# A change to a kernel

A Trainium2 kernel in raw Bass. Each change is traced through the code before it is run; then its result is given, and at the end why.

## The inputs

The reference program's inputs, by name, type and shape:

~~~text
L0_attn_hidden_states: float32 [1, 2048, 512]
L0_attn_q_w: float32 [512, 512]
L0_attn_q_b: float32 [512]
L0_attn_k_w: float32 [512, 512]
L0_attn_k_b: float32 [512]
L0_attn_v_w: float32 [512, 512]
L0_attn_v_b: float32 [512]
L0_attn_o_w: float32 [512, 512]
L0_attn_o_b: float32 [512]
L0_ffn_sw1: float32 [256, 512]
L0_ffn_swg: float32 [256, 512]
L0_ffn_sw2: float32 [512, 256]
L0_ffn_rw1: float32 [16, 256, 128]
L0_ffn_rwg: float32 [16, 256, 128]
L0_ffn_rw2: float32 [16, 128, 256]
L0_ffn_Wg: float32 [16, 512]
L0_ffn_Wdown: float32 [128, 512]
L0_ffn_Wup: float32 [512, 128]
L0_ffn_biases: float32 [16]
L1_attn_w_qkv: float32 [512, 1536]
L1_attn_w_out: float32 [512, 512]
L1_attn_q_gamma: float32 [32]
L1_attn_k_gamma: float32 [32]
L1_ffn_w_router: float32 [512]
L1_ffn_wq: float32 [512, 2048]
L1_ffn_bq: float32 [2048]
L1_ffn_wk: float32 [512, 1024]
L1_ffn_bk: float32 [1024]
L1_ffn_wv: float32 [512, 1024]
L1_ffn_bv: float32 [1024]
L1_ffn_wo: float32 [2048, 512]
L1_ffn_w_gate: float32 [512, 2048]
L1_ffn_w_up: float32 [512, 2048]
L1_ffn_w_down: float32 [2048, 512]
L1_ffn_ln1_w: float32 [512]
L1_ffn_ln2_w: float32 [512]
~~~

## The kernel

This version passes the check below. Parts that the changes do not touch are left out, as marked.

~~~python
from contextlib import ExitStack
import numpy as np
import concourse.bass as bass
from concourse import mybir
P = 128
F32 = mybir.dt.float32
F32R = mybir.dt.float32r
BF16 = mybir.dt.bfloat16
U32 = mybir.dt.uint32
I32 = mybir.dt.int32
ALU = mybir.AluOpType
ACT = mybir.ActivationFunctionType
AX = mybir.AxisListType.X
T = 2048
D = 512
NT = T // P
NC = D // P
TB = 512
NB = T // TB
BT = TB // P
BANK = 512
# ... lines 22 to 28 left out
SEL = T // 8
NS = SEL // P
NHQ, NHK, HDF = 16, 8, 128
INTER = 2048
def raw(ap):
    return ap.bitcast(F32)
# ... lines 35 to 57 left out
    def sb(self, name, shape, dt=F32):
        return self.stack.enter_context(self.nc.sbuf_tensor(self.tag + name, shape, dt))
# ... lines 60 to 63 left out
def stage_constants(nc, G, first_loads):
    zeroed, made, blocks = G.sem("const_zeroed"), G.sem("const_made"), G.sem("const_blocks")
    with nc.Block() as block:
# ... lines 67 to 70 left out
        def _(pool):
# ... lines 72 to 76 left out
            pool.affine_select(out=G.ident[:, :], in_=G.ident[:, :], compare_op=ALU.not_equal, fill=1.0,
                               base=0, pattern=[[-1, P]], channel_multiplier=1).then_inc(made, 1)
            pool.affine_select(out=G.upper[:, :], in_=G.upper[:, :], compare_op=ALU.is_ge, fill=NEG,
                               base=0, pattern=[[1, P]], channel_multiplier=-1).then_inc(made, 1)
            pool.affine_select(out=G.lower[:, :], in_=G.lower[:, :], compare_op=ALU.is_ge, fill=NEG,
                               base=0, pattern=[[-1, P]], channel_multiplier=1).then_inc(made, 1)
            pool.affine_select(out=G.strict[:, :], in_=G.strict[:, :], compare_op=ALU.is_gt, fill=0.0,
                               base=0, pattern=[[1, P]], channel_multiplier=-1).then_inc(made, 1)
# ... lines 85 to 96 left out
class SplitWeights:
    def __init__(self, G, M, tag, jobs, cols=1024, ring=2, stage=None, first=0, held=0):
        self.ring, self.first, self.held = ring, first, held
# ... lines 100 to 110 left out
    def at(self, n):
        return self.stage[:, (n + self.first) % self.ring, 0:self.pieces[n][0].shape[1]]
    def load(self, queue, first=0, end=None):
        for n in range(first, len(self.pieces) if end is None else end):
# ... lines 115 to 119 left out
    def high(self, act, first=0, end=None):
        for n in range(first, len(self.pieces) if end is None else end):
# ... lines 122 to 125 left out
    def low(self, dve, first=0, end=None):
        for n in range(first, len(self.pieces) if end is None else end):
            hi, lo = self.pieces[n][:2]
            dve.wait_ge(self.w_hi, n + 1)
            dve.tensor_tensor(lo, self.at(n), raw(hi), ALU.subtract).then_inc(self.w_lo, 1)
# ... lines 131 to 136 left out
def stage_keys(nc, G, I, S, weights):
# ... lines 138 to 149 left out
    G.wt_out = G.sem("kv_wtout")
    RING = 4
# ... lines 152 to 156 left out
    with ExitStack() as stack:
        M = Memory(nc, stack, "kv_")
# ... lines 159 to 201 left out
            def transposes(t):
                pe.wait_ge(xn_ready, t + 1)
                if t >= 2:
                    pe.wait_ge(lo_ready, t - 1)
                for c in range(NC):
                    last = pe.transpose(pss[XT[t % 2]][:, c * P:(c + 1) * P],
                                        xn[:, t % RING, c * P:(c + 1) * P], G.ident[:, :])
                last.then_inc(xt_ready, 1)
# ... lines 210 to 339 left out
        def _(dve):
# ... lines 341 to 357 left out
            def low(t):
                dve.wait_ge(hi_ready, t + 1)
                cols = slice(t * P, (t + 1) * P)
                dve.tensor_tensor(xTl[:, :, cols], turned(t), raw(xTh[:, :, cols]), ALU.subtract).then_inc(lo_ready, 1)
# ... lines 362 to 430 left out
        G.sum_of = sum_of
# ... lines 432 to 439 left out
def stage_experts(nc, G, I, S):
# ... lines 441 to 444 left out
    sums = G.sem("ex_sums")
    U = 2 * NB
    W = 2 * HID + 2 * LAT
    RING = 4
    LATE = 3
    with ExitStack() as stack:
        M = Memory(nc, stack, "ex_")
# ... lines 452 to 462 left out
        G.acc = acc
# ... lines 464 to 486 left out
        def _(pe):
# ... lines 488 to 496 left out
            def gates(i, k):
# ... lines 498 to 503 left out
                if isinstance(i, int) and i == 0 and k == 0:
                    pe.wait_ge(sums, 1)
# ... lines 506 to 512 left out
            def downs(i, k, first, last):
# ... lines 514 to 517 left out
                mm3(pe, acc[b][:, :], [(w(par, 2 * HID + half * P), (hh[:, s, :], hl[:, s, :]))],
                    start=first and 0 <= k < U and half == 0, stop=last and k >= U and half == 1,
# ... lines 520 to 522 left out
            def body(i, first, last):
                for k in range(2 * U):
# ... lines 525 to 527 left out
                    if not (first and k < LATE):
                        downs(i, k - LATE, first, last)
# ... lines 530 to 533 left out
        def _(act):
# ... lines 535 to 558 left out
            def body(i, first, last):
# ... lines 560 to 569 left out
        def _(pool):
            def split(i, e):
                n = i * 2 + e
                pool.wait_ge(w_hi, n + 1)
                pool.tensor_tensor(wl[:, e % 2, :], ws[:, e % 2, :], raw(wh[:, e % 2, :]), ALU.subtract).then_inc(w_lo, 1)
            def low(i, k):
# ... lines 576 to 578 left out
                pool.tensor_tensor(hl[:, k % RING, :], h[:, k % RING, :], raw(hh[:, k % RING, :]), ALU.subtract
                                   ).then_inc(hl_done, 1)
            split(0, 0)
            def body(i, first, last):
# ... lines 583 to 588 left out
        def _(dve):
# ... lines 590 to 594 left out
            last.then_inc(sums, 1)
            for b in range(NB):
                cols = slice(b * TB, (b + 1) * TB)
                dve.wait_ge(xl_hi, b + 1)
                dve.tensor_tensor(xll[:, cols], acc[b][:, :], raw(xlh[:, cols]), ALU.subtract).then_inc(xl_lo, 1)
# ... lines 600 to 616 left out
            def body(i, first, last):
# ... lines 618 to 624 left out
def stage_attend0(nc, G, I):
    q_mm, e_done, r_done, qp_done, z_mm, zi_done, zs_mm, at_done, link, b_in = (
        G.sem("at_" + n) for n in ("q_mm", "e", "r", "qp", "z_mm", "zi", "zs_mm", "at", "link", "b_in"))
    n_done, nqb_done, sums_made, pair_done, second_done = (G.sem("at_" + n) for n in ("n", "nqb", "sums", "pair", "second"))
    turned, kv_hi, kv_lo, m_mm, m_hi, m_lo = (G.sem("at_" + n) for n in ("turned", "kv_hi", "kv_lo", "m_mm", "m_hi", "m_lo"))
    G.u_mm = G.sem("o0_u_mm")
    acc_hi, acc_lo = G.sem("at_acc_hi"), G.sem("at_acc_lo")
    with ExitStack() as stack:
        M = Memory(nc, stack, "at_")
        qh, ql = G.wqh, G.wql
        oh, ol = M.sb("oh", [P, NC * D], F32R), M.sb("ol", [P, NC * D], F32R)
# ... lines 636 to 642 stand in the diff
        kvTh, kvTl = M.sb("kvTh", [P, NC, P], F32R), M.sb("kvTl", [P, NC, P], F32R)
        pair32, pairsel = M.sb("pair32", [P, NC, P]), M.sb("pairsel", [P, NC, P], F32R)
        second4, second = M.sb("second4", [P, NC]), M.sb("second", [P, 1])
        ks64 = M.sb("ks64", [P, NC, 2 * HD])
        zi = M.sb("zi", [P, TB])
        zh, zz = M.sb("zh", [P, TB], F32R), M.sb("zz", [P, 2, TB], F32R)
# ... lines 649 to 661 left out
        def _(pe):
# ... lines 663 to 673 left out
            def sums(b):
                wait(pe, zi_done, b - 1)
                if b == TURN - 6:
                    pe.wait_ge(kv_lo, 1)
                for g in range(NC):
                    n = b * NC + g
                    pe.wait_ge(qp_done, n + 1)
                    if n == 0:
                        pe.wait_ge(sums_made, 5)
                    last = pe.matmul(G.ps[6 + b % 2][(g % 2) * 2 * HD:(g % 2 + 1) * 2 * HD, :], ks64[:, g, :], G.X[:, n, :],
                                     start=g < 2, stop=g >= 2)
                last.then_inc(z_mm, 1)
# ... lines 686 to 697 left out
            def folded(g):
                if g == 0:
                    pe.wait_ge(acc_lo, NB)
                    weights.ready(pe, 0)
                    pe.wait_ge(kv_lo, 1)
                wait(pe, m_lo, g - 1)
                mm3(pe, G.ps[2 + g % 2][:, :], [((kvTh[:, g, :], kvTl[:, g, :]), (oh[:, chunk(g)], ol[:, chunk(g)]))]
                    ).then_inc(m_mm, 1)
            def spread(b, g):
                n = b * NC + g
                if b < NB - 1:
                    wait(pe, at_done, n - 1)
                elif g >= 2:
                    pe.wait_ge(at_done, n - 3)
                if n == 0:
                    pe.wait_ge(acc_lo, 2)
                    pe.wait_ge(pair_done, 4)
                if g == 0:
                    pe.wait_ge(zi_done, b + 1)
                pe.matmul(spread_bank(n), pairsel[:, g, :], zz[:, b % 2, :], start=True, stop=True).then_inc(zs_mm, 1)
# ... lines 718 to 721 left out
            for b in range(NB - 1):
                for g in range(NC):
                    queries(b + 1, g)
                    if b >= 1:
                        spread(b - 1, g)
                    if g == 0:
                        sums(b)
            folded(0)
            folded(1)
            spread(NB - 2, 0)
# ... lines 732 to 749 stand in the diff
                act.activation(G.acch[:, b * TB:(b + 1) * TB], G.acc[b][:, :], ACT.Copy).then_inc(acc_hi, 1)
            act.wait_ge(b_in, 16)
            act.mul(nqb[:, :], qb[:, :], -1.0).then_inc(nqb_done, 1)
            act.wait_ge(nqb_done, 1)
            def features(b):
                for g in range(NC):
# ... lines 756 to 766 left out
            for b in range(NB - 1):
                features(b + 1)
                weights.high(act, cuts[b], cuts[b + 1])
# ... lines 770 to 774 left out
        def _(pool):
# ... lines 776 to 778 left out
            sums = G.ksb[:, :, :].rearrange("p (a b) j -> p a b j", b=2)
            for a in range(2):
                for m in (0, HD // 2):
                    pool.tensor_copy(twos[:, a, :, m + 4 * a:m + 4 * a + 4], sums[:, a, :, :]).then_inc(sums_made, 1)
# ... lines 783 to 785 left out
            for m in range(2):
                pool.wait_ge(pair_done, m + 1)
                pool.affine_select(out=pairs, in_=pairs, compare_op=ALU.not_equal, fill=1.0, base=16 * m,
                                   pattern=[[P // HD, 2], [2 * HD, 2], [1, P // HD], [0, HD]], channel_multiplier=-1).then_inc(pair_done, 1)
                pool.wait_ge(second_done, m + 1)
                pool.affine_select(out=second4[:, :], in_=second4[:, :], compare_op=ALU.is_ge, fill=0.0,
                                   base=(-16, 31)[m], pattern=[[(-HD, HD)[m], NC]], channel_multiplier=(1, -1)[m]
# ... lines 793 to 796 left out
        def _(dve):
            chain = Chain(dve, link)
            for b in range(NB):
                cols = slice(b * TB, (b + 1) * TB)
                dve.wait_ge(acc_hi, b + 1)
                dve.tensor_tensor(G.accl[:, cols], G.acc[b][:, :], raw(G.acch[:, cols]), ALU.subtract).then_inc(acc_lo, 1)
# ... lines 803 to 807 left out
            def inverses(b):
                dve.wait_ge(z_mm, b + 1)
                wait(dve, zs_mm, (b - 1) * NC)
                chain.done(dve.tensor_scalar_add(zi[:, :], G.ps[6 + b % 2], RMS_EPS))
                chain.done(dve.reciprocal(zi[:, :], zi[:, :]))
                chain.done(dve.tensor_copy(zh[:, :], zi[:, :]))
                if b == 0:
                    dve.wait_ge(second_done, 3)
                    chain.done(dve.reduce_sum(second[:, :], second4[:, :], axis=AX))
                dve.scalar_tensor_tensor(zz[:, b % 2, :], raw(zh[:, :]), second[:, :], zi[:, :], ALU.mult, ALU.add
                                         ).then_inc(zi_done, 1)
            def weighed(b, g):
                n = b * NC + g
                dve.wait_ge(zs_mm, n + 1)
                dve.tensor_tensor(G.X[:, n, :], spread_bank(n), G.X[:, n, :], ALU.mult).then_inc(at_done, 1)
            def folded(g):
                dve.wait_ge(m_hi, g + 1)
                dve.tensor_tensor(ql[:, chunk(g)], G.ps[2 + g % 2][:, :], raw(qh[:, chunk(g)]), ALU.subtract).then_inc(m_lo, 1)
            for g in range(NC):
                feature(0, g)
            dve.wait_ge(kv_hi, 1)
            dve.tensor_tensor(kvTl[:, :, :], G.ps[TURN].rearrange("p (g n) -> p g n", g=NC), raw(kvTh[:, :, :]), ALU.subtract
# ... lines 830 to 850 stand in the diff
    names = ("r", "t", "h", "hh", "hl", "ath", "atl", "o_mm", "x1")
    r_done, t_done, h_done, hh_done, hl_done, ath_done, atl_done, o_mm, x1_done = (G.sem("o0_" + n) for n in names)
    u_mm = G.u_mm
    x_in = [G.sem(f"o0_x_in{n}") for n in range(2)]
    xb_done, b_in, q_mm, kh_done, kl_done = (G.sem("o0_" + n) for n in ("xb", "b_in", "q_mm", "kh", "kl"))
    k_in = [G.sem(f"o0_k_in{c}") for c in range(NC)]
    kp_high, kp_low = G.sem("o0_kp_high"), G.sem("o0_kp_low")
# ... lines 858 to 861 left out
    RING = 4
    xn_stored = [G.sem(f"b_xn_stored{n}") for n in range(RING)]
    with ExitStack() as stack:
        M = Memory(nc, stack, "o0_")
# ... lines 866 to 881 left out
        xn, wr, weighed = M.sb("xn", [P, RING, D]), M.sb("wr", [P, D]), M.sb("weighed", [P, D], BF16)
# ... lines 883 to 947 left out
        def _(pool):
# ... lines 949 to 964 left out
            for c in range(POOLED):
# ... lines 966 to 970 left out
                pool.tensor_tensor(G.accl[:, part], src, raw(G.acch[:, part]), ALU.subtract).then_inc(kp_low, 1)
# ... lines 972 to 1000 left out
            def transposes(t):
                pe.wait_ge(xn_ready, t + 1)
                if t < 2:
                    pe.wait_ge(h_done, 3)
                wait(pe, lo_ready, t - 1)
                for c in range(NC):
                    last = pe.transpose(G.ps[6 + t % 2][:, c * P:(c + 1) * P], xn[:, t % RING, c * P:(c + 1) * P],
                                        G.ident[:, :])
                last.then_inc(xt_ready, 1)
# ... lines 1010 to 1102 left out
        def _(dve):
# ... lines 1104 to 1108 left out
            def lows(n):
                b, half = n // 2, n % 2
                dve.wait_ge(hh_done, n + 1)
                dve.tensor_tensor(hsl[:, b % 2, half, :], r[n % 2], raw(hsh[:, b % 2, half, :]), ALU.subtract
                                  ).then_inc(hl_done, 1)
            def attended(b, groups):
                for g in groups:
                    dve.wait_ge(ath_done, b * NC + g + 1)
                    hi, lo = split(b, g)
                    dve.tensor_tensor(lo, G.X[:, b * NC + g, :], raw(hi), ALU.subtract).then_inc(atl_done, 1)
# ... lines 1119 to 1137 left out
            def low(t):
                dve.wait_ge(hi_ready, t + 1)
                cols = slice(t * P, (t + 1) * P)
                dve.tensor_tensor(G.xTl[:, :, cols], G.ps[6 + t % 2].rearrange("p (c n) -> p c n", c=NC),
                                  raw(G.xTh[:, :, cols]), ALU.subtract).then_inc(lo_ready, 1)
            def key_low(c):
                dve.wait_ge(kh_done, c - POOLED + 1)
                part = slice(c * D, (c + 1) * D)
                dve.tensor_tensor(G.accl[:, part], G.stage[:, (PIECES + c) % NC, :], raw(G.acch[:, part]), ALU.subtract
                                  ).then_inc(kl_done, 1)
            def score(t):
# ... lines 1149 to 1152 left out
                dve.scalar_tensor_tensor(weighed[:, :], xn[:, t % RING, :], 1.0, wr[:, :], ALU.mult, ALU.mult,
# ... lines 1154 to 1187 left out
def stage_qkv(nc, G, I, S):
# ... lines 1189 to 1193 left out
    qk_out, v_out = ([G.lasting_sem(f"qkv_{n}{k}") for k in range(2)] for n in ("qk_out", "v_out"))
    G.qk_out, G.v_out = qk_out, v_out
    G.maxima_sems = [G.lasting_sem("l1_" + n) for n in ("a_mm", "a_red", "nm", "mh", "m", "mr_mm", "mr_sb")]
    a_mm, a_red, nm_done, mh_done, m_done, mr_mm, mr_sb = G.maxima_sems
# ... lines 1198 to 1201 left out
    G.MADE = 2 * (NT - 1 - BEGIN) + 1
# ... lines 1203 to 1205 left out
    with ExitStack() as stack:
        M = Memory(nc, stack, "qkv_")
# ... lines 1208 to 1224 left out
        def last_values(queue):
            queue.dma_start(S.v[:, :, NT - 1, :].rearrange("r p n -> p r n"),
                            vbuf[NT - 1].rearrange("p (r h) n -> p r (h n)", h=2)).then_inc(v_out[(NT - 1) % 2], 16)
        def store_heads(queue, t, k):
            for part, turned in enumerate((yh, yl)):
                queue.dma_start(S.qk[k, part, :, t * P:(t + 1) * P].rearrange("(g p) t -> p g t", p=P),
                                raw(turned[:, t % 2, k, :, :])).then_inc(qk_out[t % 2], 16)
        G.last_heads, G.last_values = store_heads, last_values
# ... lines 1233 to 1235 left out
        def _(sp):
            def first_pair(b):
                for k in range(2):
                    sp.wait_ge(qk_out[k], 64 * (2 * b + 2))
                cols = slice(b * TB, (b + 1) * TB)
                for dst, which in ((G.q0, 0), (G.k0, 1)):
                    for n, part in enumerate((0, which, 1 - which)):
                        sp.dma_start(raw(dst[n * HD:(n + 1) * HD, :, cols]),
                                     S.qk[which, part, 0:2 * HD, cols].rearrange("(h d) t -> d h t", h=2)
                                     ).then_inc(first_in, 16)
            def store_values(t):
                sp.wait_ge(v_sb, t + 1)
                sp.dma_start(S.v[:, :, t, :].rearrange("r p n -> p r n"),
                             vbuf[t].rearrange("p (r h) n -> p r (h n)", h=2)).then_inc(v_out[t % 2], 16)
# ... lines 1250 to 1268 left out
        def _(pe):
# ... lines 1270 to 1275 left out
            def transposes(t):
                for k in range(2):
                    pe.wait_ge(y_done, 2 * t + k + 1)
                    wait(pe, hl_done, 2 * (t - 1) + k + 1)
                    if t == 0 and k == 1:
                        pe.wait_ge(score_sb, 1)
                    for g in range(NC):
                        last = pe.transpose(G.ps[6 + k][:, g * P:(g + 1) * P], y[:, k, g * P:(g + 1) * P], G.ident[:, :])
                    last.then_inc(yt_mm, 1)
# ... lines 1285 to 1292 left out
            def maximum(n):
                u, kind, h = sequence[n][:3]
                bank = G.ps[MAXIMA]
                if kind == "chunk":
# ... lines 1297 to 1301 left out
                    wait(pe, a_red, n)
# ... lines 1303 to 1305 left out
                else:
                    pe.wait_ge(a_red, n)
# ... lines 1308 to 1328 left out
            values(0)
            queries(2)
            keys(2)
            transposes(0)
            values(1)
            transposes(1)
            for t in range(3, NT):
# ... lines 1336 to 1343 stand in the diff
            transposes(NT - 1)
            values(NT - 1)
        @block.scalar
        def _(act):
            def high(t):
                for k in range(2):
                    act.wait_ge(yt_mm, 2 * t + k + 1)
                    if t >= 2:
                        act.wait_ge(qk_out[t % 2], 64 * (t // 2))
# ... lines 1353 to 1366 left out
            def value(t):
# ... lines 1368 to 1370 left out
                elif t >= 2:
                    act.wait_ge(v_out[t % 2], 16 * (t // 2))
# ... lines 1373 to 1409 left out
        def _(pool):
            pool.memset(vs[:, :, :, HD:2 * HD], 1.0).then_inc(ones_done, 1)
            for t in range(NT):
# ... lines 1413 to 1419 left out
                if t == NT // 2:
                    pool.wait_ge(y_done, 2 * (t + 1))
                    pool.memset(raw(G.k0[3 * HD:3 * HD + 2, :, :]), 1.0).then_inc(ones_done, 1)
# ... lines 1423 to 1425 left out
        def _(dve):
            chain = Chain(dve, link)
            def low(t):
                for k in range(2):
                    dve.wait_ge(hh_done, 2 * t + k + 1)
                    dve.tensor_tensor(yl[:, t % 2, k, :, :], G.ps[6 + k].rearrange("p (g n) -> p g n", g=NC),
                                      raw(yh[:, t % 2, k, :, :]), ALU.subtract).then_inc(hl_done, 1)
# ... lines 1433 to 1437 left out
            def inverses(t):
                dve.wait_ge(sd_done, t + 1)
                wait(dve, y_done, 2 * (t - 1))
                dve.reciprocal(rs[:, t % 2, :, :], sd[:, :, :]).then_inc(rs_done, 1)
# ... lines 1442 to 1456 left out
            def value_low(c):
                part = slice(c * D, (c + 1) * D)
                dve.wait_ge(vwh_done, c + 1)
                dve.tensor_tensor(G.wqh[:, part], G.vraw[:, c, :], raw(G.wql[:, part]), ALU.subtract).then_inc(vwl_done, 1)
            def reduce(n):
# ... lines 1462 to 1467 left out
                if k1 == u * BT + m + 1:
                    dve.memset(G.carry[:, n % 4, :], 0.0)
                    dve.tensor_tensor_reduce(G.stage[:, n % 4, 0:width], G.ps[MAXIMA][:, 0:width], mask[:, BANK - width:BANK],
                                             1.0, NEG, ALU.add, ALU.max, G.mx[:, h, m, c:c + 1]).then_inc(a_red, 1)
                else:
                    dve.reduce_max(G.mx[:, h, m, c:c + 1], G.ps[MAXIMA][:, 0:width], axis=AX).then_inc(a_red, 1)
                if n + 1 == plans[0].chunks:
                    negate()
            def negate():
                dve.wait_ge(a_red, plans[0].chunks)
# ... lines 1478 to 1483 left out
                dve.tensor_tensor(rows[:, :, :, 1:2], G.nm[:, :, :].unsqueeze(3), raw(rows[:, :, :, 0:1]),
# ... lines 1485 to 1502 left out
            inverses(0)
            turned(0, 1)
            for t in range(1, NT):
# ... lines 1506 to 1511 left out
                inverses(t)
# ... lines 1513 to 1515 left out
class Plan:
    def __init__(self, b):
# ... lines 1518 to 1522 left out
        for qt in range(q0, q1):
            first = max(0, qt - back)
            count = qt - first + 1
            pieces = max(-(-count // BT), 2 if count == BT else 1)
            cuts = [first + count * k // pieces for k in range(pieces + 1)]
            self.maxima.append((qt, list(zip(cuts, cuts[1:]))))
        self.chunks = 2 * sum(len(c) for _, c in self.maxima)
        self.back = back
def maxima_order(plans):
    sequence, late = [], []
    for u in range(2 * NB):
        chunks = [(u, "chunk", h, m, c, k0, k1) for h in range(2)
                  for m, (qt, cuts) in enumerate(plans[u % NB].maxima) for c, (k0, k1) in enumerate(cuts)]
# ... lines 1536 to 1546 left out
def stage_attend1(nc, G, I, S):
    K3 = 3 * HD
    KM = K3 + 2
# ... lines 1550 to 1557 left out
    a_mm, a_red, nm_done, mh_done, m_done, mr_mm, mr_sb = G.maxima_sems
# ... lines 1559 to 1562 left out
    w_in, w_hi, w_lo, on, ohi = (G.sem("l1_" + n) for n in ("w_in", "w_hi", "w_lo", "on", "ohi"))
    first_in, far_ones, v_first = G.sem("l1_first_in"), G.sem("l1_far_ones"), G.sem("l1_v_first")
    cut_done = G.sem("l1_cut")
    sr_in, iota_done, se_link, sel_done, pos_mm, oh_done, pick_mm = (G.sem("se_" + n) for n in (
        "sr_in", "iota", "link", "sel", "pos_mm", "oh", "pick_mm"))
    PR = 4
    LEAD = 37
    PLACES, PICKS = 4, 8
    MB = 3
# ... lines 1572 to 1577 stand in the diff
        wraw = nc.alloc_sbuf_tensor_at("l1_wraw", [P, NC, D], F32, offset=v0_at)
        pt = nc.alloc_sbuf_tensor_at("l1_pt", [P, PR, 2, TB], F32, offset=G.qw_at)
        ob = M.sb("ob", [P, 2, TB])
        dn = M.sb("dn", [P, 2 * H0 * TB // P])
# ... lines 1582 to 1592 stand in the diff
            par, b = (u // NB) % 2, u % NB
            pair = i * 2 + u // NB
            return par, b, pair * KEYS + keys_before[b], pair * CHUNKS + chunks_before[b], pair * NB + b
        @block.sync
        def _(sp):
            def load(pair, par, early):
                if not early:
                    sp.wait_ge(av_mm, (pair - 1) * KEYS)
                rows = bass.ds(pair * 2 * HD, 2 * HD)
                for dst, which, sem in ((q, 0, q_in[par]), (k, 1, k_in[par])):
                    for n, part in enumerate((0, which, 1 - which)):
                        sp.dma_start(raw(dst[par][n * HD:(n + 1) * HD, :, :]),
# ... lines 1605 to 1618 left out
            for n in range(2):
                sp.wait_ge(G.v_out[n], 16 * NT // 4)
# ... lines 1621 to 1625 left out
            for n in range(2):
                sp.wait_ge(G.v_out[n], 16 * NT // 2)
            sp.dma_start(v[0][:, NT // 2:NT, :, :], S.v[0, :, NT // 2:NT, :].rearrange("p t (h n) -> p t h n", h=2)
                         ).then_inc(v_in[0], 16)
            for n in range(2):
                sp.wait_ge(G.qk_out[n], 64 * NT // 2)
            cols = slice((NB - 1) * TB, T)
            for dst, which in ((q, 0), (k, 1)):
                for n, part in enumerate((0, which, 1 - which)):
                    sp.dma_start(raw(dst[0][n * HD:(n + 1) * HD, :, cols]),
# ... lines 1636 to 1640 left out
            def body(i, first, last):
# ... lines 1642 to 1687 left out
        SEQ = len(sequence)
        assert SEQ % MB == 0
        chunks_upto = [sum(e[1] == "chunk" for e in sequence[:n + 1]) for n in range(SEQ)]
        rows_upto = [n + 1 - c for n, c in enumerate(chunks_upto)]
        def released(i, n):
            if n < MB:
# ... lines 1694 to 1696 left out
            if sequence[n - MB][1] == "chunk":
                return a_red, i * 2 * CHUNKS + chunks_upto[n - MB]
            return mr_sb, i * 4 * NB + 2 * rows_upto[n - MB]
# ... lines 1700 to 1703 left out
        def due(i, pos, last):
            def upto(p):
                even = LEAD + round(SEQ * work[p + 1] / work[-1])
                return min(even, 17 + 8 * (p + 1)) if isinstance(i, int) and i == 0 else even
# ... lines 1708 to 1714 left out
        def _(pe):
            def maximum(i, n):
                u, kind, h = sequence[n][:3]
                par, b, _, _, no = unit(i, u)
                bank = G.ps[5 + n % MB]
                before = released(i, n)
                if before:
                    wait(pe, *before)
                if kind == "chunk":
# ... lines 1724 to 1733 left out
                    pe.matmul(out, q[par][0:K3, h, qt * P:(qt + 1) * P], k[par][0:K3, h, k0 * P:k1 * P],
# ... lines 1735 to 1741 left out
            def scores(i, u, j):
# ... lines 1743 to 1746 left out
                if j == 0:
                    pe.wait_ge(mr_sb, 2 * no + 2)
                    if isinstance(i, int) and i == 0 and u == NB:
                        pe.wait_ge(far_ones, 1)
                width = (qz - qa + 1) * P
                slot = step_slot(b, j)
                for h in range(2):
                    bank = G.ps[2 * slot + h]
                    last = pe.matmul(bank[:, 0:width], k[par][0:KM, h, kt * P:(kt + 1) * P],
                                     q[par][0:KM, h, qa * P:(qz + 1) * P], start=True, stop=True)
                last.then_inc(s_mm, 1)
            def places():
                pe.wait_ge(sel_done, 1)
                pe.wait_ge(a_red, PAIRS * CHUNKS)
# ... lines 1761 to 1773 left out
            def values(i, u, j):
# ... lines 1775 to 1781 left out
                if j == 0:
                    wait(pe, o_sb, no)
                    first = par == 0 and isinstance(i, int) and i == 0
                    if b == 0 and first:
                        pe.wait_ge(v_first, 16)
                    elif b == (2 if first else 0):
# ... lines 1788 to 1798 left out
            def body(i, first, last):
                for u in range(2 * NB):
# ... lines 1801 to 1803 left out
                    for j in range(0, steps, 2):
                        events = list(due(i, position(u, j + 1), last))
                        ahead = min(MB, len(events)) if j + 2 < steps else len(events)
# ... lines 1807 to 1814 left out
                                scores(i, u, j + 2 + n)
                            elif not end:
                                scores(i, u + 1, n)
                        for at in events[ahead:]:
                            maximum(*at)
                        values(i, u, j)
                        values(i, u, j + 1)
# ... lines 1822 to 1837 stand in the diff
                at, sign = (0, 1) if cut(b, j) == "diag" else ((qz - qa) * P, -1)
                tile = pt[:, step_part(b, j), :, at:at + P]
                pool.wait_ge(p_done, keys + j + 1)
                wait(pool, cut_done, cuts_upto(i, u, j) - 1)
# ... lines 1842 to 1856 stand in the diff
            act.activation(G.ksb[:, 0, 0:1], G.ident[:, 0:1], ACT.Exp)
            act.wait_ge(kones, 1)
            def exponentials(i, u, j):
                par, b, keys, _, no = unit(i, u)
                kt, qa, qz = plans[b].keys[j]
                n = keys + j
                width = (qz - qa + 1) * P
                slot = step_slot(b, j)
                act.wait_ge(s_mm, n + 1)
                wait(act, av_mm, n - PR + 1)
                act.activation(pt[:, step_part(b, j), :, 0:width],
                               G.banks[:, 2 * slot:2 * slot + 2, 0:width], ACT.Exp, scale=scale).then_inc(p_done, 1)
            def output(i, u):
                par, b, keys, _, no = unit(i, u)
# ... lines 1871 to 1876 stand in the diff
            def rows(i, n):
                u, kind, h = sequence[n][:3]
                if kind == "rows":
                    par, b, _, _, no = unit(i, u)
                    act.wait_ge(mr_mm, no + 1)
                    for h in range(2):
                        act.activation(q[par][K3:KM, h, b * TB:(b + 1) * TB], G.ps[5 + n % MB][h * HD:h * HD + 2, :],
# ... lines 1884 to 1886 left out
            def body(i, first, last):
                for u in range(2 * NB):
                    for j in range(0, len(plans[u % NB].keys), 2):
# ... lines 1890 to 1893 left out
                        if j == 0 and u == 0 and not first:
# ... lines 1895 to 1911 left out
        def _(dve):
# ... lines 1913 to 1917 left out
            def reduce(i, n):
# ... lines 1919 to 1926 left out
                if diag or edge:
                    dve.memset(carry[:, n % 4, :], 0.0)
                    masked = edges[:, BANK + P - width:BANK + P] if diag else edges[:, 0:width]
                    dve.tensor_tensor_reduce(cutoff[:, n % 4, 0:width], G.ps[5 + n % MB][:, 0:width], masked, 1.0, NEG,
                                             ALU.add, ALU.max, mx[:, h, m, c:c + 1]).then_inc(a_red, 1)
                else:
                    dve.reduce_max(mx[:, h, m, c:c + 1], G.ps[5 + n % MB][:, 0:width], axis=AX).then_inc(a_red, 1)
                if chunks_upto[n] == (u // NB) * CHUNKS + chunks_before[u % NB] + plans[u % NB].chunks:
                    negate(i, u)
            def negate(i, u):
                par, b, _, chunks, no = unit(i, u)
                pieces = max(len(c) for _, c in plans[b].maxima)
                dve.wait_ge(a_red, chunks + plans[b].chunks)
# ... lines 1940 to 1945 left out
                dve.tensor_tensor(rows[:, :, :, 1:2], nm[:, :, :].unsqueeze(3), raw(rows[:, :, :, 0:1]),
                                  ALU.subtract).then_inc(m_done, 1)
            tokens = Chain(dve, se_link)
            def segments(t):
                cuts = sorted({*range(0, T + 1, BANK), t * P})
                return list(zip(cuts, cuts[1:]))
            def rank(t, n):
                own, pieces = G.score[:, t:t + 1], segments(t)
                if t == 0 and n == 0:
                    dve.memset(count[:, :, :], 0.0)
                    dve.wait_ge(iota_done, 5)
                    dve.tensor_copy(number[:, :, 0], numi[:, :])
                    dve.tensor_copy(number[:, :, 1], parti[:, :])
                    dve.tensor_copy(onesb[:, :], G.ones[:, :])
                    tokens.done(dve.tensor_copy(order[:, :], ordi[:, :]))
# ... lines 1961 to 1966 left out
                tokens.done(dve.scalar_tensor_tensor(same[:, t % 2, :], sr[:, t * P:(t + 1) * P], own, before[:, :],
                                                     ALU.is_equal, ALU.mult, accum_out=count[:, t, n:n + 1]))
                if t == NT - 1:
                    tokens.done(dve.reduce_sum(rank_of[:, :], count[:, :, :], axis=AX))
                    dve.tensor_scalar(sel[:, :], rank_of[:, :], float(SEL), None, ALU.is_lt).then_inc(sel_done, 1)
                    dve.wait_ge(sel_done, 1)
            def ranked(position, tiles, first, steps):
                todo = [(t, n) for t in tiles for n in range(len(segments(t)) + 1)]
                upto = lambda p: min(len(todo), max(0, -(-len(todo) * (p - first + 1) // steps)))
                for t, n in todo[upto(position - 1):upto(position)]:
                    rank(t, n)
            def onehots():
                dve.wait_ge(pos_mm, 1)
                tokens.done(dve.scalar_tensor_tensor(place[:, :], G.ps[6][:, 0:NT], 1.0, sel[:, :], ALU.add, ALU.mult))
                for t in range(NT):
                    dve.tensor_scalar(onehot[:, t, :], order[:, :], place[:, t:t + 1], None, ALU.is_equal
# ... lines 1983 to 1990 left out
            def body(i, first, last):
                for u in range(2 * NB):
                    for j in range(len(plans[u % NB].keys)):
                        for at in due(i, position(u, j), last) if j % 2 else ():
                            reduce(*at)
                        if first:
# ... lines 1997 to 1999 left out
                        if last and u == 2 * NB - 2 and j % 2 == 0 and j // 2 < NC:
# ... lines 2001 to 2003 left out
                            dve.tensor_tensor(G.out_wl[:, part], wraw[:, c, :], raw(G.out_wh[:, part]), ALU.subtract
# ... lines 2005 to 2008 left out
                    if last and u == 2 * NB - 1:
# ... lines 2010 to 2015 left out
                        for g in range(NC):
                            dve.wait_ge(ohi, g + 1)
                            dve.tensor_tensor(G.out_ol[:, g, :], G.out_o[:, g, :], raw(G.out_oh[:, g, :]), ALU.subtract)
            looped(dve, PAIRS // 2, body)
class Routed:
    ROWS = 4
    def __init__(self, G, M):
# ... lines 2023 to 2026 left out
        self.hT = M.sb("hT", [P, NC, SEL])
# ... lines 2028 to 2065 left out
def stage_output1(nc, G, I, S, R, out):
    ohi, olo, on, o_mm, res, link = (G.sem("o1_" + n) for n in ("hi", "lo", "on", "mm", "res", "link"))
# ... lines 2068 to 2073 left out
    with ExitStack() as stack:
        M = Memory(nc, stack, "o1_")
# ... lines 2076 to 2088 left out
        def _(sp):
# ... lines 2090 to 2092 left out
            def inverses(b):
                if b == 3:
                    sp.wait_ge(on, NC)
                spread_inverses(sp, S, b, z[:, b % 2, :, :], z_in[b - 1])
# ... lines 2097 to 2100 left out
            inverses(1)
# ... lines 2102 to 2114 left out
            inverses(2)
# ... lines 2116 to 2118 left out
            inverses(3)
# ... lines 2120 to 2148 left out
        def _(dve):
# ... lines 2150 to 2156 left out
            def low(b, g):
                dve.wait_ge(ohi, (b - 1) * NC + g + 1)
                dve.tensor_tensor(ol[b][:, g, :], o[b][:, g, :], raw(oh[b][:, g, :]), ALU.subtract).then_inc(olo, 1)
# ... lines 2160 to 2200 left out
def stage_routed(nc, G, I, R, out):
    names = ("tab_mm", "tab", "qk_mm", "turn", "y", "hTh", "hTl", "vwh", "vwl", "v_mm", "v", "link")
# ... lines 2203 to 2222 left out
    with ExitStack() as stack:
        M = Memory(nc, stack, "ro_")
# ... lines 2225 to 2227 left out
        qT = M.far("qT", [P, NHQ, SEL])
# ... lines 2229 to 2232 left out
        kT = M.far("kT", [P, NHK, SEL])
# ... lines 2234 to 2242 left out
        t1, cosT, sinT = M.sb("t1", [P, 3, SEL]), M.sb("cosT", [P, SEL]), M.sb("sinT", [P, SEL])
# ... lines 2244 to 2248 left out
        hTh, hTl = (at(n, [P, NC, SEL], R.bias_at + k * 4 * KB) for k, n in ((1, "hTh"), (2, "hTl")))
        oTh = [at("oTh0", [P, NHQ // 2, SEL], kT_at), at("oTh1", [P, NHQ // 2, SEL], v_at)]
        oTl = at("oTl", [P, NHQ, SEL], qT_at)
        mTh = at("mTh", [P, NF, SEL], qT_at)
        mTl = [at("mTl0", [P, NF // 2, SEL], kT_at), at("mTl1", [P, NF // 2, SEL], v_at)]
        hT2h, hT2l = at("hT2h", [P, NC, SEL], R.bias_at), at("hT2l", [P, NC, SEL], R.hT_at)
# ... lines 2255 to 2296 left out
        def _(pool):
# ... lines 2298 to 2301 left out
            def value_low(p):
                whole, hi, low = value_piece(p)
                pool.wait_ge(vwh_done, p + 1)
                pool.tensor_tensor(low, whole, raw(hi), ALU.subtract).then_inc(vwl_done, 1)
            def output_low(h):
                whole, hi, low = wo[h]
                pool.wait_ge(woh_done, h + 1)
                pool.tensor_tensor(low, whole, raw(hi), ALU.subtract).then_inc(wol_pool, 1)
# ... lines 2310 to 2319 left out
            for f in range(NF):
# ... lines 2321 to 2330 left out
                pool.tensor_tensor(low, whole, raw(hi), ALU.subtract).then_inc(wdl_done, 1)
# ... lines 2332 to 2337 left out
        def _(pe):
            def product(n):
                w, _, h = head(n)
                wait(pe, turn_done, n - 3)
                for c in range(NC):
                    last = pe.matmul(G.ps[n % 4][:, 0:SEL], w[:, c, h * HDF:(h + 1) * HDF], hT[:, c, :], start=c == 0, stop=c == NC - 1)
# ... lines 2344 to 2381 left out
            def spread(h):
                pe.wait_ge(pn_done, h + 1)
                wait(pe, pt_done, h - 1)
                for j in range(3):
                    last = pe.transpose(G.ps[2 + h % 2][:, j * P:(j + 1) * P], pr[:, h % 3, j * P:(j + 1) * P], G.ident[:, :])
                last.then_inc(pt_mm, 1)
# ... lines 2388 to 2398 left out
            for h in range(NHQ):
                if h + 2 < NHQ:
                    scores(h + 2)
                spread(h)
# ... lines 2403 to 2442 left out
            def down(m, first, end):
                rows = slice(m * P, (m + 1) * P)
                for f in range(first, end):
# ... lines 2446 to 2462 left out
        def _(act):
            act.wait_ge(tab_mm, 1)
            act.activation(cosT[:, :], G.ps[6][:, 0:SEL], ACT.Copy).then_inc(tab_done, 1)
            act.wait_ge(tab_mm, 2)
            for k in range(2):
                act.activation(sinT[k * P // 2:(k + 1) * P // 2, :], G.ps[7][(1 - k) * P // 2:(2 - k) * P // 2, 0:SEL], ACT.Copy
# ... lines 2469 to 2494 left out
            def spread(h):
                act.wait_ge(pt_mm, h + 1)
                wait(act, av_mm, h - 1)
                act.activation(pt[:, h % 2, :], G.ps[2 + h % 2][:, 0:3 * P], ACT.Copy).then_inc(pt_done, 1)
            def output(h):
                act.wait_ge(av_mm, h + 1)
                act.activation(qT[:, h, :], G.ps[4 + h % 2][:, 0:SEL], ACT.Copy).then_inc(o_done, 1)
# ... lines 2502 to 2506 left out
            for h in range(NHQ):
                spread(h)
# ... lines 2509 to 2570 left out
        def _(dve):
            chain = Chain(dve, link)
            def turned(n):
                _, dst, _ = head(n)
                part = G.ps[n % 4][:, 0:SEL]
# ... lines 2576 to 2588 left out
            for m in range(NS):
                cols = slice(m * P, (m + 1) * P)
                dve.wait_ge(hTh_done, m + 1)
                dve.tensor_tensor(hTl[:, :, cols], hT[:, :, cols], raw(hTh[:, :, cols]), ALU.subtract).then_inc(hTl_done, 1)
# ... lines 2593 to 2599 left out
            def weight_low(h):
                whole, hi, low = wo[h]
                dve.wait_ge(woh_done, h + 1)
                dve.tensor_tensor(low, whole, raw(hi), ALU.subtract).then_inc(wol_dve, 1)
# ... lines 2604 to 2619 left out
            def output_low(h):
                dve.wait_ge(oh_done, h + 1)
                dve.tensor_tensor(oTl[:, h, :], qT[:, h, :], raw(oTh[h // 8][:, h % 8, :]), ALU.subtract).then_inc(ol_done, 1)
            def gate_up_low(fb, n):
                whole, hi, low, ln = gu_piece(fb, n)
                dve.wait_ge(guh_done, fb * 2 * NC + n + 1)
                dve.scalar_tensor_tensor(low, whole, ln, raw(hi), ALU.mult, ALU.subtract).then_inc(gul_done, 1)
# ... lines 2627 to 2641 left out
            for m in range(NS):
                dve.wait_ge(hh_done, m + 1)
                dve.tensor_tensor(hT2l[:, :, m * P:(m + 1) * P], G.ps[6 + m].rearrange("p (c n) -> p c n", c=NC),
                                  raw(hT2h[:, :, m * P:(m + 1) * P]), ALU.subtract).then_inc(hl_done, 1)
# ... lines 2646 to 2660 left out
            def turned_low(j):
                fb, m = divmod(j, NS)
                dve.wait_ge(mh_done, j + 1)
                dve.tensor_tensor(mTl[fb // 2][:, fb % 2 * 4:(fb % 2 + 1) * 4, m * P:(m + 1) * P], G.ps[6 + j % 2].rearrange("p (i n) -> p i n", i=HB),
                                  raw(mTh[:, fb * 4:(fb + 1) * 4, m * P:(m + 1) * P]), ALU.subtract).then_inc(ml_done, 1)
# ... lines 2666 to 2700 left out
        M = Memory(nc, stack)
# ... lines 2702 to 2730 left out
    S = Scratch(nc)
    with ExitStack() as stack:
        G = Globals(nc, stack)
# ... lines 2734 to 2862 left out
~~~

## The check

Each version is built for the chip and then run in the instruction-level simulator with its race detector on. The run must end, and the outputs must be finite and agree with the reference within bounds. A version can fail by a data race, a semaphore race, a deadlock, NaN or inf, wrong values, a read of memory that it has not written, or a refusal by the build. The simulator fills memory that was never written with NaN and refuses most reads of bytes that still belong to an earlier tile. The race detector takes semaphore waits and drains, with what follows from them, as order. Queue order serves between TensorE's matmuls and transposes, except in the row-tile case below; on another engine it does not order a compute instruction's write after an earlier compute instruction's read, whatever the distance. It also counts as data races, when nothing orders them, two engines on one PSUM bank and 32-partition quadrant, reads included; two matmuls from different row tiles of one tiling mode into one bank and quadrant; and two Pool instructions in which different Q7 cores both read or both write the same 16 partitions, the cores being counted from each operand's start partition. A wait on an engine's compute instruction covers its earlier compute instructions. Most reads of SBUF or PSUM bytes last written under another tensor's name are refused, padding included.

## Change 1, to the kernel above

~~~diff
--- before.py
+++ after.py
@@ -636,7 +636,7 @@
         weights = SplitWeights(G, M, "o0s_", [
             (h[:, :], l[:, :], I[n + "T"].rearrange("(c p) n -> p c n", p=P))
             for n, (h, l) in (("o", (oh, ol)), ("sw1", G.sw["sw1"]), ("swg", G.sw["swg"]))], cols=D, ring=NC, stage=G.stage)
-        cuts = [0, 3, 6, 8]
+        cuts = [0, 4, 8, 8]
         assert cuts[-1] == len(weights.pieces)
         qb, nqb = M.sb("qb", [P, NC]), M.sb("nqb", [P, NC])
         e, r = M.sb("e", [P, 2, TB]), M.sb("r", [P, 2, TB])
@@ -732,18 +732,16 @@
             spread(NB - 2, 1)
             weights.ready(pe, 2)
             shared_part(0, "swg")
-            sums(NB - 1)
+            folded(2)
+            folded(3)
             spread(NB - 2, 2)
             spread(NB - 2, 3)
-            folded(2)
-            folded(3)
+            sums(NB - 1)
             shared_part(0, "sw1")
             shared_part(1, "swg")
-            spread(NB - 1, 0)
-            spread(NB - 1, 1)
+            for g in range(NC):
+                spread(NB - 1, g)
             shared_part(1, "sw1")
-            spread(NB - 1, 2)
-            spread(NB - 1, 3)
         @block.scalar
         def _(act):
             for b in range(NB):
@@ -830,21 +828,23 @@
                               ).then_inc(kv_lo, 1)
             for b in range(NB - 1):
                 for g in range(NC):
+                    if b == NB - 2 and g == NC - 1:
+                        weighed(b - 1, g)
                     feature(b + 1, g)
-                    if b >= 1:
+                    if b >= 1 and not (b == NB - 2 and g == NC - 1):
                         weighed(b - 1, g)
                     if g == 0:
                         inverses(b)
                 weights.low(dve, cuts[b], cuts[b + 1])
+            folded(0)
+            folded(1)
             weighed(NB - 2, 0)
             weighed(NB - 2, 1)
-            folded(0)
-            folded(1)
-            inverses(NB - 1)
             folded(2)
             folded(3)
             weighed(NB - 2, 2)
             weighed(NB - 2, 3)
+            inverses(NB - 1)
             for g in range(NC):
                 weighed(NB - 1, g)
 def stage_output0(nc, G, I, S):
@@ -1336,8 +1336,8 @@
                 queries(t)
                 maxima(t, 0)
                 keys(t)
+                transposes(t - 1)
                 maxima(t, 1)
-                transposes(t - 1)
                 if t >= 4:
                     values(t - 2)
             values(NT - 2)
@@ -1572,6 +1572,8 @@
     with ExitStack() as stack:
         M = Memory(nc, stack, "l1_")
         edges, cutoff, carry, mx, nm, mrow = M.sb("edges", [P, BANK + P]), G.stage, G.carry, G.mx, G.nm, G.mrow
+        before, turn = M.sb("before", [P, P]), M.sb("turn", [P, 2])
+        M.sb("even", [P, 6])
         q, k = [G.q0, M.sb("q", [P, 2, T], F32R)], [G.k0, M.sb("k", [P, 2, T], F32R)]
         v0_at = nc.sbuf_base
         v = [M.sb(f"v{par}", [P, NT, 2, 2 * HD]) for par in range(2)]
@@ -1582,11 +1584,10 @@
         sr, junk, same = G.out_o1[:, :, :].rearrange("p g n -> p (g n)"), M.sb("junk", [P, 2, T], BF16), M.sb("same", [P, 2, P])
         count, rank_of, sel = M.sb("count", [P, NT, 6]), M.sb("rank", [P, NT]), M.sb("sel", [P, NT], BF16)
         place, numi, ordi = M.sb("place", [P, NT]), M.sb("numi", [P, NT], I32), M.sb("ordi", [P, SEL], I32)
-        order, before = M.sb("order", [P, SEL]), M.sb("before", [P, P])
+        order = M.sb("order", [P, SEL])
         onehot, number = junk[:, :, :].rearrange("p a (b n) -> p (a b) n", n=SEL), M.sb("number", [P, NT, 2], BF16)
         onesb, parti = M.sb("onesb", [P, P], BF16), M.sb("parti", [P, NT], I32)
         picked = M.sb("picked", [P, NS, 2])
-        turn = M.sb("turn", [P, 2])
         G.clear_semaphores()
         block = stack.enter_context(nc.Block())
         def unit(i, u):
@@ -1822,16 +1823,21 @@
             looped(pe, PAIRS // 2, body)
         @block.gpsimd
         def _(pool):
-            for n in range(2):
-                pool.wait_ge(G.v_out[n], 16 * NT // 2)
-                pool.wait_ge(G.qk_out[n], 64 * NT // 2)
             pool.memset(before[:, :], 1.0).then_inc(iota_done, 1)
-            pool.iota(numi[:, :], [[1, NT]], base=0, channel_multiplier=0).then_inc(iota_done, 1)
-            pool.iota(parti[:, :], [[0, NT]], base=0, channel_multiplier=1).then_inc(iota_done, 1)
-            pool.iota(ordi[:, :], [[1, SEL]], base=1, channel_multiplier=0).then_inc(iota_done, 1)
-            pool.wait_ge(iota_done, 4)
+            pool.wait_ge(iota_done, 1)
             pool.affine_select(out=before[:, :], in_=before[:, :], compare_op=ALU.is_gt, fill=0.0, base=0,
                                pattern=[[-1, P]], channel_multiplier=1).then_inc(iota_done, 1)
+            pool.wait_ge(iota_done, 2)
+            def numbers():
+                for n in range(2):
+                    pool.wait_ge(G.v_out[n], 16 * NT // 2)
+                    pool.wait_ge(G.qk_out[n], 64 * NT // 2)
+                pool.iota(numi[:, :], [[1, NT]], base=0, channel_multiplier=0).then_inc(iota_done, 1)
+                pool.iota(parti[:, :], [[0, NT]], base=0, channel_multiplier=1).then_inc(iota_done, 1)
+                pool.iota(ordi[:, :], [[1, SEL]], base=1, channel_multiplier=0).then_inc(iota_done, 1)
+                pool.wait_ge(iota_done, 5)
+                pool.memset(raw(k[1][K3:KM, :, :]), 1.0).then_inc(far_ones, 1)
+                pool.wait_ge(far_ones, 1)
             def masked(i, u, j):
                 par, b, keys, _, no = unit(i, u)
                 kt, qa, qz = plans[b].keys[j]
@@ -1842,15 +1848,13 @@
                 pool.tensor_tensor(turn[:, :], before[:, 0:2], before[:, 0:2], ALU.mult)
                 pool.affine_select(out=tile, in_=tile, compare_op=ALU.is_ge, fill=0.0, base=0,
                                    pattern=[[0, 2], [sign, P]], channel_multiplier=-sign).then_inc(cut_done, 1)
-            pool.wait_ge(iota_done, 5)
-            pool.wait_ge(a_red, 2 * MB)
-            pool.memset(raw(k[1][K3:KM, :, :]), 1.0).then_inc(far_ones, 1)
-            pool.wait_ge(far_ones, 1)
             def body(i, first, last):
                 for u in range(2 * NB):
                     for j in range(len(plans[u % NB].keys)):
                         if cut(u % NB, j) is not None:
                             masked(i, u, j)
+                    if first and u == 0:
+                        numbers()
             looped(pool, PAIRS // 2, body)
         @block.scalar
         def _(act):
@@ -1871,6 +1875,10 @@
                 act.wait_ge(av_mm, keys + len(plans[b].keys))
                 if i_at_least(i, u, 2):
                     act.wait_ge(o_out[b % 2], (i * 4 + (u // 2)) * 64)
+                if not i_at_least(i, u, 1):
+                    for n in range(2):
+                        act.wait_ge(G.v_out[n], 16 * NT // 2)
+                        act.wait_ge(G.qk_out[n], 64 * NT // 2)
                 act.activation(ob[:, b % 2, :], G.ps[4], ACT.Copy).then_inc(o_sb, 1)
             def i_at_least(i, u, n):
                 return not isinstance(i, int) or i * 2 * NB + u >= n
~~~

### Trace

1. The hunks, in order.
- H1: `cuts` becomes [0, 4, 8, 8]; touches `weights.high`/`low`, `w_hi`, `w_lo`, the 4-slot `G.stage` ring.
- H2: TensorE tail of attend0 reordered; `m_lo`, `at_done`, `zi_done`, `z_mm`, banks 2, 3, 7, `spread_bank`.
- H3: VectorE tail reordered; `weighed(1, 3)` goes before `feature(3, 3)`, `inverses(3)` goes later.
- H4: in qkv, `transposes(t - 1)` goes before `maxima(t, 1)`; banks 6, 7, `MAXIMA`, `y_done`, `hl_done`, `a_red`.
- H5, H6: `before` and `turn` are allocated after `edges`, plus an unused `even`; later tiles shift.
- H7, H8: Pool builds `before` at once; the `v_out`/`qk_out` waits, three iotas and the `k[1]` memset move into `numbers()`, called after unit 0; `pool.wait_ge(a_red, 2 * MB)` is removed.
- H9: ScalarE waits on `v_out` and `qk_out` before the first write of `ob`.

2. H1. Trip b=0 splits pieces 0 to 3, trip b=1 pieces 4 to 7, trip b=2 none (`range(8, 8)`). Can a group outrun the ring of NC = 4? Pieces 4 to 7 reuse slots 0 to 3, whose readers `low(0..3)` run at the end of VectorE's trip 0 and need only `w_hi` 1 to 4, from ScalarE's trip 0. No group exceeds four pieces, so there is no cycle. The bodies of `load` and `high` are left out. `cuts[-1] == 8` keeps the assert true.

3. H2 and H3, progress. TensorE: folded 0, 1; spread n=8, 9; `shared_part(0, "swg")`; folded 2, 3; spread n=10, 11; `sums(3)`; two shared parts; spread n=12 to 15; `shared_part(1, "sw1")`. VectorE: folded 0, 1; weighed 8, 9; folded 2, 3; weighed 10, 11; `inverses(3)`; weighed 12 to 15.
- TensorE `folded(2)` waits `m_lo >= 1`, `folded(3)` waits `m_lo >= 2`; both come from VectorE's first two calls, which need only `m_hi` 1 and 2.
- Spread n=8, 9 wait `at_done >= 7, 8`, given inside the loop. Spread n=10, 11 wait `at_done >= 9, 10`, from weighed 8 and 9.
- `sums(3)` waits `zi_done >= 2` and `qp_done` up to 16, all produced in the loop.
- `inverses(3)` waits `z_mm >= 4`, after VectorE work that needs `m_hi` up to 4 and `zs_mm >= 12`; TensorE issues the folded and spread calls behind both before `sums(3)`.
- The moved `weighed(1, 3)` waits `zs_mm >= 8`; `spread(1, 3)` waits `at_done >= 6`, and follows `queries(3, 3)`, whose waits are left out.
Both engines now walk the same sequence.

4. H2 and H3, memory. Spread n=12 and n=13 have no `at_done` wait. Is their bank free? `spread_bank` is left out, but n=12 waits `zi_done >= 4`. That increment now follows weighed 8 to 11 and folded 0 to 3 on VectorE, and a wait covers the engine's earlier instructions, so it covers more than it did before. `inverses(3)` writes `zz[:, 1, :]`, last read by spread n=4 to 7, guarded by `wait(dve, zs_mm, (b - 1) * NC)` = 8. Bank 7 for `sums(3)` was read by `inverses(1)`, guarded by `zi_done >= 2`. Banks 2 and 3 are guarded by `wait(pe, m_lo, g - 1)`. The body of `shared_part` is left out; each call still follows every wait on `m_lo`, `at_done` and `zi_done` that preceded it.

5. H4. At t=3, `transposes(2)` waits `y_done >= 5, 6` and `hl_done >= 3, 4`; at t=15, `transposes(14)` waits `y_done >= 29, 30` and `hl_done >= 27, 28`. These guards of banks 6 and 7 are inside the function and move with it; `maximum` keeps its `a_red` waits. Could VectorE need a chunk of `maxima(t, 1)` before Pool increments `y_done` for tile t-1? The order of that loop is in lines left out.

6. H5 and H6, space. `before` 512 B, `turn` 8 B and `even` 24 B now stand ahead of `q`; only `even` is new. `v0_at` is read from `nc.sbuf_base` after the shift, so `wraw` follows `v[0]`. Nothing printed reads `even`. The total cannot be formed.

7. H7, `iota_done`. Memset gives 1, wait 1; `affine_select` gives 2, wait 2; the iotas give 3, 4, 5, wait 5. Each waited value has one way to be reached: 1 and 2 are waited on before further increments are issued, and 5 is the total. VectorE's `dve.wait_ge(iota_done, 5)` still covers `numi`, `parti`, `ordi` and `before`. The read `before[:, 0:2]` in `masked` follows `pool.wait_ge(iota_done, 2)`.

8. H7, Pool neighbours. The Trainium skill, GPSIMD Engine Reference, states that consecutive Pool instructions are no barrier between Q7 cores. The memset of `k[1][K3:KM]` starts at partition `K3`, not 0, so its cores are counted differently from its neighbours'. Before it stands `pool.wait_ge(iota_done, 5)`, which covers the iotas and the earlier `affine_select` of `masked`; after it stands `pool.wait_ge(far_ones, 1)`. TensorE reads those rows at u = 4 behind `pe.wait_ge(far_ones, 1)`. Both sides are closed.

9. H8, the removed `a_red >= 6`. `a_red` is a lasting semaphore from qkv, whose `reduce` has a branch at `n + 1 == plans[0].chunks`. For query tiles 0 to 3 with key counts 1, 2, 3, 4 the pieces are 1, 1, 1, 2, so 10 chunks. If qkv reaches that branch, the value 6 was met before this block began and the wait ordered nothing new.

10. H7, the waits that left the head of Pool's queue: `v_out[n] >= 128` and `qk_out[n] >= 512`. The Trainium skill, DMA: Bandwidth & Descriptors, states that only the full semaphore count shows a DMA finished. The last qkv stores still read `vbuf`, `yh` and `yl` while this stage's tiles take over SBUF. Which writes leaned on those waits?
- `numi`, `parti`, `ordi`, the `k[1]` rows: `numbers()` repeats the waits ahead of them.
- `number`, `order`: behind `iota_done >= 5`, hence behind the same waits. The `count` memset precedes that wait, as it did.
- `ob`: its write follows `av_mm`; any order through Pool is lost, and H9 restores it, since `i_at_least(0, 0, 1)` is false for the first unit only. Later ScalarE writes follow in its queue.
- `before` and `turn`: now written with no store wait, at the 520 B after the 2560 B of `edges`. The qkv allocations are left out, so an overlap with a buffer still being stored cannot be shown.

11. H8, progress. `numbers()` runs after Pool's last `masked` of unit 0, which waits on `p_done`. VectorE's `rank(0, 0)` blocks on `iota_done >= 5`. A cycle needs `rank(0, 0)` to come before a `reduce` on which those exponentials depend. `ranked` takes its start as the argument `first`; the call is left out. The stores counted in `numbers()` cannot depend on Pool's masking, because Pool used to wait for them first.

12. Weighing. No printed line yields a fault: steps 2 to 4, 7 and 8 close on quoted waits. Three places rest on lines left out: the early write of `before` and `turn` (a possible data race), the start of `ranked` and the VectorE order in qkv (possible deadlocks). The riskiest new access that can be decided is the first write of `ob`, closed by `act.wait_ge(G.v_out[n], 16 * NT // 2)` and `act.wait_ge(G.qk_out[n], 64 * NT // 2)`. The forecast is a pass, with a data race on the relocated tiles as the likeliest alternative.

Verdict before the run: it passes the check (chance of passing: 64 in 100).

### Result

The version passed the check. It also gave the right result on a Trainium2 chip.

## Why change 1 passed

A near version failed with a data race:

~~~text
RaceCondition: Single-core race (core 0)
WRITE(l1_ob) without proper synchronization with prior op READ(qkv_yh) that updates qkv_qk_out1 to 464, but this WRITE only waited on qkv_qk_out1 >= 448. The prior op is SDMA packets on HWDGE queue of SP (qSPDynamicHW) engines 0,1,2,3,4,5,6,7,8,9,10,11,12,13,14,15 (#224 on engine 0).
Prior Instruction I-7328 :  SP DMACopy out=[dt.float32@layer1_qk_set+1920:[[2048, 128], [262144, 4], [1, 128]]] in=[dt.float32@qkv_yh_set+1024:[[2048, 128], [128, 4], [1, 128]]] queue=qSPDynamicHW mode=Copy oob_is_err=True cce_op=AluOpType.bypass single_packet=False ant_dge_precooked=True  update:S[qkv_qk_out1]+=16
[cut]
~~~

From that version to this one:

~~~diff
--- before.py
+++ after.py
@@ -1876,4 +1876,8 @@
                 if i_at_least(i, u, 2):
                     act.wait_ge(o_out[b % 2], (i * 4 + (u // 2)) * 64)
+                if not i_at_least(i, u, 1):
+                    for n in range(2):
+                        act.wait_ge(G.v_out[n], 16 * NT // 2)
+                        act.wait_ge(G.qk_out[n], 64 * NT // 2)
                 act.activation(ob[:, b % 2, :], G.ps[4], ACT.Copy).then_inc(o_sb, 1)
             def i_at_least(i, u, n):
~~~

The change moves Pool's waits on `G.v_out` and `G.qk_out` from the head of its queue into `numbers()`, which runs after unit 0. The message shows `l1_ob` lying on bytes that a qkv store still reads under the name `qkv_yh`. In the earlier passing kernel the first write of `ob` had no wait of its own on these stores. It was likely ordered through Pool: store waits, `cut_done`, `av_mm`, then `act.wait_ge(av_mm, ...)`; the TensorE wait on `cut_done` is not printed.

With Pool's waits moved, that chain is gone, and without the four added lines no wait orders the write after tile 15's stores. The near version's write had seen only `qkv_qk_out1 >= 448`, while the store I-7328 brings the semaphore to 464. Tile 15's four stores take it from 448 to 512 in steps of 16.

The added `act.wait_ge(G.qk_out[n], 64 * NT // 2)` waits for 512, the full count. `i_at_least(i, u, 1)` is false only for i = 0, u = 0, so the wait stands before the first copy into `ob`, and ScalarE issues the later copies behind it.

The rule: a compute instruction's write over bytes that a DMA reads must be ordered after that DMA's completion, here by a wait for its full count. The message states the missing order; the Trainium skill, DMA: Bandwidth & Descriptors, states that only the full increment shows a DMA complete. Whether the `v_out` wait alone is needed was not run.

The trace in hindsight. Step 10 decided it: it listed the writes that leaned on the moved waits, named `ob`, and closed it with the added waits at 128 and 512; the near version's race confirms that place. Step 10 did not print the Pool chain and could not show the overlap with `yh`, since the qkv allocations are left out. Steps 2, 4, 5, 9 and 11 rested partly on left-out lines. The pass settles the three open doubts for the check: no race on the early writes of `before` and `turn`, and no deadlock at `ranked` or in the qkv order.

To carry over. When waits on a previous stage's store semaphores are moved later on one engine's queue, list every first write to the new stage's SBUF tiles, on all engines, that was ordered only through those waits. Check that each one that may land on bytes a store still reads still follows a wait for the full DMA count.
